# A change to a kernel

A Trainium2 kernel in Tile for eight cores. Each change is traced through the code before it is run; then its result is given, and at the end why.

## The reference

~~~python
import numpy as np
import jax
import jax.numpy as jnp
def _softmax(x, axis=-1):
    return jax.nn.softmax(x, axis=axis)
def _gelu(x):
    return jax.nn.gelu(x, approximate=True)
def _silu(x):
    return jax.nn.silu(x)
def _sigmoid(x):
    return jax.nn.sigmoid(x)
def _layernorm(x, axis=-1, eps=1e-05):
    m = jnp.mean(x, axis=axis, keepdims=True)
    v = jnp.var(x, axis=axis, keepdims=True)
    return (x - m) / jnp.sqrt(v + eps)
def _scatter_add(tgt, idx, src, axis=0):
    return tgt.at[idx].add(src)
def _segment_sum(src, seg, n):
    return jax.ops.segment_sum(src, seg, n)
kernel_name = 'mk_macaron_d1_jaxref_r8_17dc33'
def setup_float32(seed: int=0):
    np.random.seed(seed)
    _w = jnp.asarray
    def _L0_attn_setup():
        import jax, jax.numpy as jnp
        import numpy as np
        B, T, C, R = (8, 128, 128, 64)
        EPS = 1e-05
        key = jax.random.key(0)
        ks = jax.random.split(key, 8)
        x = jax.random.normal(ks[0], (B, T, C), dtype=jnp.float32)
        W_attn = jax.random.normal(ks[1], (3 * C, C), dtype=jnp.float32) * 0.02
        W_proj = jax.random.normal(ks[2], (C, C), dtype=jnp.float32) * 0.02
        lora_attn_A = jax.random.normal(ks[3], (C, R), dtype=jnp.float32) * 0.02
        lora_attn_B = jax.random.normal(ks[4], (R, 3 * C), dtype=jnp.float32) * 0.02
        lora_proj_A = jax.random.normal(ks[5], (C, R), dtype=jnp.float32) * 0.02
        lora_proj_B = jax.random.normal(ks[6], (R, C), dtype=jnp.float32) * 0.02
        bn_gamma = jnp.ones((3 * C,), dtype=jnp.float32)
        bn_beta = jnp.zeros((3 * C,), dtype=jnp.float32)
        return {'x': x, 'W_attn': W_attn, 'W_proj': W_proj, 'lora_attn_A': lora_attn_A, 'lora_attn_B': lora_attn_B, 'lora_proj_A': lora_proj_A, 'lora_proj_B': lora_proj_B, 'bn_gamma': bn_gamma, 'bn_beta': bn_beta}
    _L0_attn_in = _L0_attn_setup()
    def _L0_ffn_setup():
        import jax, jax.numpy as jnp
        import numpy as np
        TOP_K = 8
        NUM_EXPERTS = 32
        HIDDEN = 128
        EXPERT_DIM = 64
        key = jax.random.key(0)
        k1, k2, k3, k4 = jax.random.split(key, 4)
        hidden_states = jax.random.normal(k1, (1, 256, HIDDEN), dtype=jnp.float32)
        gate_w = jax.random.normal(k2, (NUM_EXPERTS, HIDDEN), dtype=jnp.float32) * 0.02
        gate_up_w = jax.random.normal(k3, (NUM_EXPERTS, 2 * EXPERT_DIM, HIDDEN), dtype=jnp.float32) * 0.02
        down_w = jax.random.normal(k4, (NUM_EXPERTS, HIDDEN, EXPERT_DIM), dtype=jnp.float32) * 0.02
        return {'hidden_states': hidden_states, 'gate_w': gate_w, 'gate_up_w': gate_up_w, 'down_w': down_w}
    _L0_ffn_in = _L0_ffn_setup()
    _d = {'L0_attn_x': _L0_attn_in['x'], 'L0_attn_W_attn': _L0_attn_in['W_attn'], 'L0_attn_W_proj': _L0_attn_in['W_proj'], 'L0_attn_lora_attn_A': _L0_attn_in['lora_attn_A'], 'L0_attn_lora_attn_B': _L0_attn_in['lora_attn_B'], 'L0_attn_lora_proj_A': _L0_attn_in['lora_proj_A'], 'L0_attn_lora_proj_B': _L0_attn_in['lora_proj_B'], 'L0_attn_bn_gamma': _L0_attn_in['bn_gamma'], 'L0_attn_bn_beta': _L0_attn_in['bn_beta'], 'L0_ffn_gate_w': _L0_ffn_in['gate_w'], 'L0_ffn_gate_up_w': _L0_ffn_in['gate_up_w'], 'L0_ffn_down_w': _L0_ffn_in['down_w']}
    _x0 = _d['L0_attn_x']
    _d['L0_attn_x'] = jax.random.normal(jax.random.fold_in(jax.random.key(0), 1), (8, 512, 128), dtype=_x0.dtype)
    del _x0
    return _d
def reference_float32(L0_attn_x, L0_attn_W_attn, L0_attn_W_proj, L0_attn_lora_attn_A, L0_attn_lora_attn_B, L0_attn_lora_proj_A, L0_attn_lora_proj_B, L0_attn_bn_gamma, L0_attn_bn_beta, L0_ffn_gate_w, L0_ffn_gate_up_w, L0_ffn_down_w):
    def _L0_attn_ref(x, W_attn, W_proj, lora_attn_A, lora_attn_B, lora_proj_A, lora_proj_B, bn_gamma, bn_beta):
        import jax, jax.numpy as jnp
        import numpy as np
        B, T, C, R = (8, 128, 128, 64)
        EPS = 1e-05
        Bb, Tt, Cc = x.shape
        Wm_attn = W_attn + (lora_attn_A @ lora_attn_B).reshape(W_attn.shape)
        xa = jnp.einsum('btc,dc->btd', x, Wm_attn)
        mean = xa.mean(axis=(0, 1))
        var = xa.var(axis=(0, 1))
        xa = (xa - mean) * jax.lax.rsqrt(var + EPS) * bn_gamma + bn_beta
        q, k, v = jnp.split(xa, 3, axis=-1)
        scale = 1.0 / jnp.sqrt(jnp.asarray(Cc, dtype=x.dtype))
        att = jnp.einsum('btc,bsc->bts', q, k) * scale
        causal = jnp.tril(jnp.ones((Tt, Tt), dtype=bool))
        att = jnp.where(causal[None, :, :], att, -jnp.inf)
        att = jax.nn.softmax(att, axis=-1)
        y = jnp.einsum('bts,bsc->btc', att, v)
        y = jnp.einsum('btc,dc->btd', y, W_proj)
        Wm_proj = W_proj + (lora_proj_A @ lora_proj_B).reshape(W_proj.shape)
        y = jnp.einsum('btc,dc->btd', y, Wm_proj)
        return y
    def _L0_ffn_ref(hidden_states, gate_w, gate_up_w, down_w):
        import jax, jax.numpy as jnp
        import numpy as np
        TOP_K = 8
        NUM_EXPERTS = 32
        HIDDEN = 128
        EXPERT_DIM = 64
        B, S, H = hidden_states.shape
        x = hidden_states.reshape(-1, H)
        logits = x @ gate_w.T
        probs = jax.nn.softmax(logits.astype(jnp.float32), axis=-1)
        top_w, top_idx = jax.lax.top_k(probs, TOP_K)
        top_w = top_w / jnp.sum(top_w, axis=-1, keepdims=True)
        top_w = top_w.astype(x.dtype)
        comb = jnp.sum(jax.nn.one_hot(top_idx, NUM_EXPERTS, dtype=x.dtype) * top_w[..., None], axis=1)
        def body(acc, ws):
            guw, dw, w_e = ws
            gu = x @ guw.T
            g, u = jnp.split(gu, 2, axis=-1)
            y = u * jax.nn.silu(g) @ dw.T
            return (acc + y * w_e[:, None], None)
        init = jnp.zeros_like(x)
        out, _ = jax.lax.scan(body, init, (gate_up_w, down_w, comb.T))
        return out.reshape(B, S, H)
    x = L0_attn_x
    x = x + 0.5 * _L0_ffn_ref(_layernorm(x, axis=-1), L0_ffn_gate_w, L0_ffn_gate_up_w, L0_ffn_down_w)
    x = x + _L0_attn_ref(_layernorm(x, axis=-1), L0_attn_W_attn, L0_attn_W_proj, L0_attn_lora_attn_A, L0_attn_lora_attn_B, L0_attn_lora_proj_A, L0_attn_lora_proj_B, L0_attn_bn_gamma, L0_attn_bn_beta)
    x = x + 0.5 * _L0_ffn_ref(_layernorm(x, axis=-1), L0_ffn_gate_w, L0_ffn_gate_up_w, L0_ffn_down_w)
    return x
_drawn_inputs = setup_float32
def setup_float32(seed=0):
    import zlib
    import numpy as np
    out = dict(_drawn_inputs(seed))
    spreads = {'L0_attn_bn_gamma': (1.0, 0.6), 'L0_attn_bn_beta': (0.0, 0.8)}
    factors = {'L0_attn_W_attn': 5.479,
     'L0_attn_W_proj': 4.777,
     'L0_attn_lora_attn_A': 8.0,
     'L0_attn_lora_attn_B': 8.0,
     'L0_attn_lora_proj_A': 8.0,
     'L0_attn_lora_proj_B': 8.0,
     'L0_ffn_gate_w': 8.0,
     'L0_ffn_gate_up_w': 8.0,
     'L0_ffn_down_w': 8.0}
    for name, (base, spread) in spreads.items():
        noise = np.random.default_rng([zlib.crc32(name.encode()), seed]).standard_normal(out[name].shape)
        drawn = base * np.exp(spread * noise) if base else spread * noise
        out[name] = jnp.asarray(drawn.astype(out[name].dtype))
    for name, factor in factors.items():
        out[name] = (out[name] * factor).astype(out[name].dtype)
    return out
def setup_inputs():
    return {k: jnp.asarray(v).astype(jnp.bfloat16) for k, v in setup_float32(0).items()}
def reference(**inputs):
    out = reference_float32(**{k: v.astype(jnp.float32) for k, v in inputs.items()})
    return jax.tree.map(lambda v: v.astype(jnp.bfloat16), out)
~~~

## The kernel

This version passes the check below. Parts that the changes do not touch are left out, as marked.

~~~python
import concourse.bass as bass
import concourse.tile as tile
from concourse import mybir
from concourse.libnrt import PhysicalAddress, get_dma_mask_from_physical, logical_to_physical_core_id
from concourse.masks import make_identity
F32 = mybir.dt.float32
BF16 = mybir.dt.bfloat16
ALU = mybir.AluOpType
ACT = mybir.ActivationFunctionType
AX = mybir.AxisListType
PSUM = bass.MemoryType.PSUM
EPS = 1e-5
NEG = -1.0e30
P = 128
def input_shard_spec():
    eight = ("core_a", "core_b", "hbm")
    return {"L0_attn_x": (eight, None, None),
            "L0_ffn_gate_up_w": (None, eight, None),
            "L0_ffn_down_w": (None, None, eight)}
def kernel(tc, ins, outs):
    nc = tc.nc
    x_in = ins["L0_attn_x"]
# ... lines 23 to 26 left out
    with ExitStack() as st:
        cst = st.enter_context(tc.sbuf_pool(name="cst", bufs=1))
        wk = st.enter_context(tc.sbuf_pool(name="wk", bufs=1))
        rot = st.enter_context(tc.sbuf_pool(name="rot", bufs=16))
        pg = st.enter_context(tc.tile_pool(name="pg", bufs=2, space=PSUM))
        pu = st.enter_context(tc.tile_pool(name="pu", bufs=2, space=PSUM))
        py = st.enter_context(tc.tile_pool(name="py", bufs=2, space=PSUM))
        pm = st.enter_context(tc.tile_pool(name="pm", bufs=2, space=PSUM))
        x_sb = cst.tile([P, 2, 2, 128], BF16, name="x_sb")
        nc.sync.dma_start(out=x_sb[:].rearrange("p h i c -> p h (i c)"),
                          in_=x_in[0].rearrange("(h p i) c -> p h (i c)", h=2, i=2))
        wgu = cst.tile([P, 2, 2, 128], BF16, name="wgu")
# ... lines 39 to 42 left out
        gate_sb = cst.tile([32, 128], BF16, name="gate_sb")
        nc.sync.dma_start(out=gate_sb[:], in_=ins["L0_ffn_gate_w"][:, :])
        dwn = cst.tile([P, 32, 8], BF16, name="dwn")
        with nc.allow_non_contiguous_dma("short rows"):
            nc.sync.dma_start(out=dwn[:], in_=ins["L0_ffn_down_w"].rearrange("e h d -> h e d"))
        wat = cst.tile([P, 3, 128], BF16, name="wat")
        la = cst.tile([P, 64], BF16, name="la")
        lb = cst.tile([64, 384], BF16, name="lb")
        wpr = cst.tile([P, 128], BF16, name="wpr")
        pa = cst.tile([P, 64], BF16, name="pa")
        pb = cst.tile([64, 128], BF16, name="pb")
        gam = cst.tile([P, 3], BF16, name="gam")
        bet = cst.tile([P, 3], BF16, name="bet")
        def load_attn():
            nc.sync.dma_start(out=wat[:], in_=ins["L0_attn_W_attn"].rearrange("(i j) c -> i j c", j=3))
            nc.sync.dma_start(out=la[:], in_=ins["L0_attn_lora_attn_A"][:, :])
            nc.sync.dma_start(out=lb[:], in_=ins["L0_attn_lora_attn_B"][:, :])
            nc.sync.dma_start(out=wpr[:], in_=ins["L0_attn_W_proj"][:, :])
            nc.sync.dma_start(out=pa[:], in_=ins["L0_attn_lora_proj_A"][:, :])
            nc.sync.dma_start(out=pb[:], in_=ins["L0_attn_lora_proj_B"][:, :])
            with nc.allow_non_contiguous_dma("gamma/beta"):
                nc.sync.dma_start(out=gam[:], in_=ins["L0_attn_bn_gamma"].rearrange("(g p) -> p g", p=P))
                nc.sync.dma_start(out=bet[:], in_=ins["L0_attn_bn_beta"].rearrange("(g p) -> p g", p=P))
        nc.scalar.preload_act_table_set("natural_log_exp_and_others")
        ident = cst.tile([P, 128], BF16, name="ident")
        make_identity(nc, ident[:])
        cmat = cst.tile([P, 128], BF16, name="cmat")
        nc.gpsimd.tensor_scalar_add(cmat[:], ident[:], -1.0 / 128)
        epsb = cst.tile([P, 1], F32, name="epsb")
        nc.gpsimd.memset(epsb[:], EPS)
        mhalf = cst.tile([P, 4], F32, name="mhalf")
        nc.gpsimd.memset(mhalf[:], -0.5)
        identf = cst.tile([P, 128], F32, name="identf")
        msk = cst.tile([P, 2, 2, 128], BF16, name="msk")
        def late_consts():
            nc.gpsimd.tensor_copy(identf[:], ident[:])
            nc.gpsimd.memset(msk[:], 0.0)
            for i in range(2):
                for k in range(2):
                    nc.gpsimd.affine_select(out=msk[:, i, k, :], in_=msk[:, i, k, :], pattern=[[-1, 128]],
                                            compare_op=ALU.is_ge, fill=NEG, base=(0 if k <= i else -1),
                                            channel_multiplier=1)
        wT = [cst.tile([P, 8, 2, 128], BF16, name=f"wT{t}") for t in range(2)]
        dT = cst.tile([P, 8, 2, 128], BF16, name="dT")
        myw = [cst.tile([P, 2, 128], BF16, name=f"myw{t}") for t in range(2)]
        myd = cst.tile([P, 2, 128], BF16, name="myd")
        def prep_w(t, copy):
            ps = (pg, pu)[t].tile([P, 2, 128], BF16, tag="gu"[t], name=f"wt{t}")
            for b in range(2):
                nc.tensor.transpose(ps[:, b, :], wgu[:, t, b, :], ident[:])
            copy(myw[t][:], ps[:])
        pd = pg.tile([P, 2, 128], BF16, tag="g")
        def prep_d_pe():
            dwv = dwn[:].rearrange("h e (k b) -> h b (e k)", k=4)
            for b in range(2):
                nc.tensor.transpose(pd[:, b, :], dwv[:, b, :], ident[:])
        def share(cc, sem, dst, src):
            return cc.remote_dma_broadcast_einops(
                dst[:].rearrange("p r b h -> p r (b h)"), src[:].rearrange("p b h -> p (b h)"),
                remote_sem=sem, repeat="R p f -> S p R f")
        def ln_stats(src, n, nm):
            st6 = wk.tile([P, n, 6], F32, name="st6" + nm)
            mv = wk.tile([P, n, 2], F32, name="mv" + nm)
            for i in range(n):
                nc.vector.bn_stats(out=st6[:, i, :], in_=src[i])
            for i in range(n):
                nc.vector.bn_aggr(out=mv[:, i, :], in_=st6[:, i, :])
            return mv
        def ln_rstd(mv, n, nm, on_act):
            rs = wk.tile([P, n], F32, name="rs" + nm)
            nmr = wk.tile([P, n], F32, name="nmr" + nm)
            if on_act:
                lv = wk.tile([P, n], F32, name="lv" + nm)
                nc.scalar.activation(lv[:], mv[:, :, 1], ACT.Ln, bias=epsb[:])
                nc.scalar.activation(rs[:], lv[:], ACT.Exp, scale=-0.5)
            else:
                ve = wk.tile([P, n], F32, name="ve" + nm)
                nc.vector.tensor_scalar_add(ve[:], mv[:, :, 1], EPS)
                nc.gpsimd.tensor_tensor(rs[:], ve[:], mhalf[:, :n], op=ALU.pow)
            return rs, nmr
        def ln_nmr(mv, rs, nmr):
            nc.vector.scalar_tensor_tensor(nmr[:], mv[:, :, 0], -1.0, rs[:], op0=ALU.mult, op1=ALU.mult)
        def ln_apply(src, mv, rs, nmr, o, zT, nm, engs=("dve", "act")):
            z = wk.tile([P, 2, 128], BF16, name="z" + nm)
            def norm():
                for i in range(2):
                    k = o + i
                    if engs[i] == "act":
                        nc.scalar.activation(z[:, i, :], src[k], ACT.Identity, bias=nmr[:, k:k + 1],
                                             scale=rs[:, k:k + 1])
                    else:
                        eng = nc.vector if engs[i] == "dve" else nc.gpsimd
                        eng.tensor_scalar(z[:, i, :], src[k], mv[:, k, 0:1], rs[:, k:k + 1],
                                          op0=ALU.subtract, op1=ALU.mult)
            pz = []
            def turn():
                pz.append(pm.tile([P, 2, 128], BF16, tag="m", name="pz" + nm))
                for i in range(2):
                    nc.tensor.transpose(pz[0][:, i, :], z[:, i, :], ident[:])
            def keep(copy):
                copy(zT, pz[0][:].rearrange("p i t -> p (i t)"))
            def flip(copy=nc.vector.tensor_copy):
                turn()
                keep(copy)
            flip.turn, flip.keep = turn, keep
            return norm, flip
        gateT = cst.tile([P, 32], BF16, name="gateT")
        gateC = cst.tile([P, 2, 32], BF16, name="gateC")
        def router(n, nm, zTs, gT, use_exp, rs=None):
            r = {}
            def logits():
                r["pl"] = pl = pm.tile([P, n, 32], F32, tag="m", name="pl" + nm)
                for i in range(n):
                    for k, g in enumerate(gT):
                        nc.tensor.matmul(pl[:, i, :], zTs[i // 2][:, (i % 2) * 128:(i % 2 + 1) * 128], g,
                                         start=(k == 0), stop=(k == len(gT) - 1))
            def maxes():
                pl = r["pl"]
                r["m8"] = m8 = wk.tile([P, n, 8], F32, name="m8" + nm)
                r["rep"] = wk.tile([P, n, 32], F32, name="rep" + nm)
                r["lg"] = lg = wk.tile([P, n, 32], F32, name="lg" + nm)
                r["wbs"] = [None] * (n // 2)
                for i in range(n):
                    nc.vector.max(out=m8[:, i, :], in_=pl[:, i, :])
            def shift():
                pl, m8, lg = r["pl"], r["m8"], r["lg"]
                if rs is not None:
                    for i in range(n):
                        nc.vector.tensor_scalar(lg[:, i, :], pl[:, i, :], m8[:, i, 0:1], rs[:, i:i + 1],
                                                op0=ALU.subtract, op1=ALU.mult)
                else:
                    nc.vector.tensor_tensor(lg[:], pl[:], m8[:, :, 0:1].to_broadcast([P, n, 32]), op=ALU.subtract)
            def top8():
                maxes()
                shift()
            def match():
                for i in range(n):
                    nc.vector.match_replace(out=r["rep"][:, i, :], in_to_replace=r["m8"][:, i, :],
                                            in_values=r["pl"][:, i, :], imm_value=NEG)
            def act():
                r["ex"] = ex = wk.tile([P, n, 32], F32, name="ex" + nm)
                if use_exp:
                    r["ins"] = nc.scalar.activation(ex[:], r["lg"][:], ACT.Exp)
                else:
                    r["th"] = th = wk.tile([P, n, 32], F32, name="th" + nm)
                    r["ins"] = nc.scalar.activation(th[:], r["lg"][:], ACT.Tanh, scale=0.5)
            def denom(eng=nc.gpsimd):
                r["dn"] = dn = wk.tile([P, n, 32], F32, name="dn" + nm)
                eng.tensor_scalar(dn[:], r["th"][:], -1.0, 1.0, op0=ALU.mult, op1=ALU.add)
            def quot():
                nc.vector.reciprocal(r["dn"][:], r["dn"][:])
            def numer():
                nc.vector.scalar_tensor_tensor(r["ex"][:], r["th"][:], 1.0, r["dn"][:], op0=ALU.add, op1=ALU.mult)
            def mask():
                ex = r["ex"]
                nc.vector.scalar_tensor_tensor(ex[:], r["rep"][:], 0.1 * NEG, ex[:], op0=ALU.is_lt, op1=ALU.mult)
            def total():
                r["sm"] = sm = wk.tile([P, n], F32, name="sm" + nm)
                nc.vector.tensor_reduce(out=sm[:], in_=r["ex"][:], axis=AX.X, op=ALU.add)
            def inverse():
                nc.vector.reciprocal(r["sm"][:], r["sm"][:])
            def expand(hh):
                r["cbx"] = cbx = wk.tile([P, 2, 32, 4], BF16, name=f"cbx{nm}{hh}")
                for i in range(2):
                    nc.vector.tensor_scalar(cbx[:, i], r["ex"][:, 2 * hh + i].unsqueeze(2).to_broadcast([P, 32, 4]),
                                            r["sm"][:, 2 * hh + i:2 * hh + i + 1], None, op0=ALU.mult)
            def turn(hh):
                r["pw"] = pw = pm.tile([P, 2, 128], BF16, tag="m", name=f"pw{nm}{hh}")
                for i in range(2):
                    nc.tensor.transpose(pw[:, i, :], r["cbx"][:, i].rearrange("p e k -> p (e k)"), ident[:])
            def keep(hh, copy=nc.vector.tensor_copy):
                r["wbs"][hh] = wbc = wk.tile([P, 256], BF16, name=f"wbc{nm}{hh}")
                copy(wbc[:], r["pw"][:].rearrange("p i t -> p (i t)"))
            def spread(hh):
                turn(hh)
                keep(hh)
            return SimpleNamespace(**{k: v for k, v in locals().items() if callable(v)}, r=r)
        def ffn_front(jj, zT, act_u):
            g = pg.tile([P, 2, 256], F32, tag="g")
            u = pu.tile([P, 2, 256], F32, tag="u")
# ... lines 223 to 226 left out
            s = rot.tile([P, 2, 256], BF16, tag="s")
            nc.scalar.activation(s[:], g[:], ACT.Silu)
            if act_u:
                ub = rot.tile([P, 2, 256], BF16, tag="ub")
# ... lines 231 to 233 left out
        def ffn_t(s, u):
            t = rot.tile([P, 2, 256], BF16, tag="t")
            nc.vector.tensor_tensor(t[:], s[:], u[:], op=ALU.mult)
            return t
        def ffn_h(t, wbc, pool_h):
            h = rot.tile([P, 2, 256], BF16, tag="h")
            eng = nc.gpsimd if pool_h else nc.vector
            eng.tensor_tensor(h[:], t[:], wbc[:].unsqueeze(1).to_broadcast([P, 2, 256]), op=ALU.mult)
            return h
        def ffn_y(jj, h, y, first, last):
            for b in range(2):
                for i in range(2):
                    nc.tensor.matmul(y[:, i, :], h[:, b, i * 128:(i + 1) * 128], dT[:, jj, b, :],
                                     start=(first and jj == 0 and b == 0 and i == 0),
                                     stop=last, skip_group_check=True)
        ORDERED = {mybir.EngineType.PE, mybir.EngineType.DVE, mybir.EngineType.Activation}
        ALL4 = ORDERED | {mybir.EngineType.Pool}
        def ffn_stream(zTs, wbs, y, started, hooks, pool_h, act_u, lag, h_from=(0, 0), mid={}, late={}):
            fs, ts, hs = [], [], {}
            for n in range(-1, 20):
                if n < 15:
                    fs.append(ffn_front((n + 1) % 8, zTs[(n + 1) // 8], n + 1 in act_u))
                for f in mid.get(n, ()):
                    f()
                due = [m for m in range(16) if max(m, h_from[m // 8]) + 1 == n and m not in pool_h]
                if n != 15 and 0 <= n < 16:
                    ts.append(ffn_t(*fs[n]))
                for m in due:
                    hs[m] = ffn_h(ts[m], wbs()[m // 8], False)
                if n == 15:
                    ts.append(ffn_t(*fs[n]))
                for f in hooks.get(n, ()):
                    f()
                for m in range(16):
                    if m in pool_h and max(m, h_from[m // 8]) == n:
                        hs[m] = ffn_h(ts[m], wbs()[m // 8], True)
                for f in late.get(n, ()):
                    f()
                for m in range(16):
                    if m + lag[m] == n:
                        ffn_y(m % 8, hs[m], y[m // 8], not started, lag[m] + m == max(lag[k] + k for k in range(m // 8 * 8, m // 8 * 8 + 8)))
        def ffn_list(seq, zTs, wbs, y, started, ops, pool_h, act_u):
            g, u, sv, tv, hv = {}, {}, {}, {}, {}
            names = seq.split()
            down = [[k for k in names if k[0] == "Y" and int(k[1:]) // 8 == h] for h in range(2)]
            for k in names:
                if k in ops:
                    ops[k]()
                    continue
                kind, n = k[0], int(k[1:])
                jj, h = n % 8, n // 8
                if kind in "GU":
                    ps = (pg if kind == "G" else pu).tile([P, 2, 256], F32, tag=kind.lower(), name=f"{kind}{n}")
                    for b in range(2):
                        nc.tensor.matmul(ps[:, b, :], wT[jj % 2][:, 4 * (kind == "U") + jj // 2, b, :], zTs[h],
                                         start=True, stop=True)
                    (g if kind == "G" else u)[n] = ps
                elif kind == "S":
                    sv[n] = rot.tile([P, 2, 256], BF16, tag="s", name="s")
                    nc.scalar.activation(sv[n][:], g[n][:], ACT.Silu)
                elif kind == "B":
                    ub = rot.tile([P, 2, 256], BF16, tag="ub")
                    nc.scalar.copy(ub[:], u[n][:])
                    u[n] = ub
                elif kind == "T":
                    tv[n] = ffn_t(sv[n], u[n])
                elif kind == "H":
                    hv[n] = ffn_h(tv[n], wbs()[h], n in pool_h)
                else:
                    first, last = k == down[h][0] and not started, k == down[h][-1]
                    for b in range(2):
                        for i in range(2):
                            nc.tensor.matmul(y[h][:, i, :], hv[n][:, b, i * 128:(i + 1) * 128], dT[:, jj, b, :],
                                             start=(first and b == 0 and i == 0), stop=last, skip_group_check=True)
        x_t = [x_sb[:, 0, 0, :], x_sb[:, 0, 1, :], x_sb[:, 1, 0, :], x_sb[:, 1, 1, :]]
        xT = wk.tile([P, 512], BF16, name="xT")
        zTa = [wk.tile([P, 256], BF16, name=f"zTa{h}") for h in range(2)]
        ys = [py.tile([P, 2, 128], F32, tag="y", name=f"y1{h}") for h in range(2)]
        warm = pg.tile([P, 128], F32, tag="g", name="warm")
        def busy(n, w=None, cols=128):
            for _ in range(n):
                if w is None:
                    nc.tensor.matmul(warm[:], ident[:], ident[:], start=True, stop=True)
                else:
                    nc.tensor.matmul(w[:, :cols], ident[:], xT[:, :cols], start=True, stop=True)
        order = tc.manual_schedule(engines=ALL4)
        order.__enter__()
        st6 = wk.tile([P, 4, 6], F32, name="st6a")
        mv = wk.tile([P, 4, 2], F32, name="mva")
        busy(3)
        px = pm.tile([P, 4, 128], BF16, tag="m")
# ... lines 325 to 331 left out
        ps = pm.tile([P, 32], BF16, tag="m")
# ... lines 333 to 335 left out
        pc = pu.tile([P, 32], F32, tag="u")
# ... lines 337 to 341 left out
        rs, nmr = ln_rstd(mv, 4, "a", True)
        ln_nmr(mv, rs, nmr)
        r1 = router(4, "a", [xT[:, 0:256], xT[:, 256:512]], [gateC[:, 0, :], gateC[:, 1, :]], True, rs)
        an0, af0 = ln_apply(x_t, mv, rs, nmr, 0, zTa[0][:], "a0")
        an1, af1 = ln_apply(x_t, mv, rs, nmr, 2, zTa[1][:], "a1", ("pool", "pool"))
# ... lines 347 to 353 left out
        nc.vector.tensor_scalar_mul(myd[:], pd[:], 0.5)
        r1.match()
        with tc.collective(replica_groups=groups, shared_outs=[wT[0][:], wT[1][:], dT[:]], sems=3) as cc:
            sems = cc.sems
# ... lines 358 to 362 left out
            late_consts()
            cc.wait_inc(sems[1], incs[1], acquire=[wT[1][:]])
            cc.wait_inc(sems[2], incs[2], acquire=[dT[:]])
        with tc.issue_after(trigger.ins):
            load_attn()
        r1.act()
        ld0 = nc.scalar.preload_act_table_set("silu_and_others")
        for h in range(2):
            nc.tensor.matmul(ys[h][:].rearrange("p i c -> p (i c)"), ident[:],
                             x_sb[:, h].rearrange("p i c -> p (i c)"),
                             start=True, stop=False, skip_group_check=True)
        busy(5)
        af1()
        r1.mask()
        r1.total()
        r1.inverse()
        r1.expand(0)
        wmT = cst.tile([P, 128, 3], BF16, name="wmT")
        wcT = cst.tile([P, 128], BF16, name="wcT")
        wmTf = wmT[:].rearrange("p i j -> p (i j)")
        lpT = cst.tile([64, 2, 128], BF16, name="lpT")
        wmpT = cst.tile([P, 128], BF16, name="wmpT")
        def prep_a0():
            ps = pm.tile([64, 2, 128], BF16, tag="m")
            nc.tensor.transpose(ps[:, 0, :], la[:], ident[:])
            nc.tensor.transpose(ps[:, 1, :], pa[:], ident[:])
            nc.scalar.copy(lpT[:], ps[:])
        def prep_a1():
            ps = pm.tile([P, 3, 128], F32, tag="m")
            for j in range(3):
                nc.tensor.matmul(ps[:, j, :], wat[:, j, :], ident[:], start=True, stop=False)
                nc.tensor.matmul(ps[:, j, :], lb[:, j * 128:(j + 1) * 128], lpT[:, 0, :], start=False, stop=True)
            nc.scalar.copy(wmT[:].rearrange("p i j -> p j i"), ps[:])
        def prep_p1():
            ps = pm.tile([P, 128], F32, tag="m")
            nc.tensor.matmul(ps[:], wpr[:], ident[:], start=True, stop=False)
            nc.tensor.matmul(ps[:], pb[:], lpT[:, 1, :], start=False, stop=True)
            nc.scalar.copy(wmpT[:], ps[:])
        def prep_p2():
            ps = pm.tile([P, 128], F32, tag="m")
            nc.tensor.matmul(ps[:], wpr[:], wmpT[:], start=True, stop=True)
            nc.scalar.copy(wcT[:], ps[:])
        gqk = cst.tile([P, 2], F32, name="gqk")
        gbv = cst.tile([P, 2], F32, name="gbv")
        vp = [wk.tile([P, 2, 130], BF16, name=f"vp{h}") for h in range(2)]
        def prep_bn():
            nc.gpsimd.tensor_tensor(gqk[:, 0:1], gam[:, 0:1], gam[:, 1:2], op=ALU.mult)
            nc.gpsimd.tensor_tensor(gqk[:, 1:2], bet[:, 0:1], gam[:, 1:2], op=ALU.mult)
            nc.gpsimd.tensor_scalar_mul(gqk[:], gqk[:], float(128 ** -0.5))
            nc.gpsimd.tensor_copy(gbv[:, 0:1], gam[:, 2:3])
            nc.gpsimd.tensor_copy(gbv[:, 1:2], bet[:, 2:3])
            for h in range(2):
                nc.gpsimd.memset(vp[h][:, :, 128:129], 1.0)
        xq = wk.tile([P, 512], F32, name="xq")
        xkv = wk.tile([P, 2, 512], BF16, name="xkv")
        bst = wk.tile([P, 3, 2, 6], F32, name="bst")
        zTb = [wk.tile([P, 256], BF16, name=f"zTb{h}") for h in range(2)]
        def project(h, c):
            pool, tag = (((pm, "m"), (pu, "u"), (pu, "u")), ((pg, "g"), (pg, "g"), (pm, "m")))[h][c]
            ps = pool.tile([P, 256], F32, tag=tag, name=f"qkv{h}{c}")
            nc.tensor.matmul(ps[:], wmTf[:, c * 128:(c + 1) * 128], zTb[h][:], start=True, stop=True)
            return ps
        def evacuate(h, c, ps):
            if c == 0:
                nc.scalar.copy(xq[:, h * 256:(h + 1) * 256], ps[:])
            else:
                nc.scalar.copy(xkv[:, c - 1, h * 256:(h + 1) * 256], ps[:])
        def count(h, c, ps):
            nc.vector.bn_stats(out=bst[:, c, h, :], in_=ps[:])
        srcs = [[ys[h][:, i, :] for i in range(2)] for h in range(2)]
        ra = {}
        def ln2a_stats():
            ra["mv"] = ln_stats(srcs[0], 2, "b0")
        def ln2a_rstd():
            ra["rs"] = ln_rstd(ra["mv"], 2, "b0", True)
        def ln2a_norm():
            n, ra["flip"] = ln_apply(srcs[0], ra["mv"], *ra["rs"], 0, zTb[0][:], "b0", ("dve", "dve"))
            n()
        LAG1 = (5, 5, 5, 5, 5, 4, 3, 3, 5, 5, 4, 4, 4, 5, 4, 3)
        ffn_stream([zTa[0][:], zTa[1][:]], lambda: r1.r["wbs"], ys, True, {
            0: [lambda: r1.spread(0)], 2: [lambda: r1.expand(1)], 3: [lambda: r1.spread(1)],
            7: [prep_bn],
            12: [prep_a0],
            13: [ln2a_stats],
            14: [lambda: nc.scalar.preload_act_table_set("natural_log_exp_and_others")],
            16: [ln2a_rstd, prep_a1, ln2a_norm],
        }, (0, 1, 2, 5, 7, 9, 11, 13), (1, 3, 5, 7, 9, 10, 11, 13, 14), LAG1)
        w1 = pg.tile([P, 512], F32, tag="g", name="w1")
        mvb = ln_stats(srcs[1], 2, "b1")
        ra["flip"](nc.scalar.copy)
        busy(3, w1, 512)
        pa_ = [project(0, c) for c in range(3)]
        rsb, nmrb = ln_rstd(mvb, 2, "b1", True)
        nb, fb = ln_apply(srcs[1], mvb, rsb, nmrb, 0, zTb[1][:], "b1", ("dve", "dve"))
        nb()
        for c in range(3):
            count(0, c, pa_[c])
        fb(nc.scalar.copy)
        for c in range(3):
            evacuate(0, c, pa_[c])
        busy(2, w1, 512)
        pb_ = [project(1, c) for c in range(3)]
        for c in range(3):
            count(1, c, pb_[c])
            evacuate(1, c, pb_[c])
        prep_p1()
        prep_p2()
        w2 = pu.tile([P, 512], F32, tag="u", name="w2")
        busy(9, w2, 512)
        every = wk.tile([P, 8, 3, 12], F32, name="every")
        with tc.collective(replica_groups=groups, shared_outs=[every[:]], sems=1) as cc:
            (recv,) = cc.sems
            inc = cc.remote_dma_broadcast_einops(
                every[:].rearrange("p r c s -> p r (c s)"), bst[:].rearrange("p c h s -> p (c h s)"),
                remote_sem=recv, repeat="R p f -> S p R f")
            cc.wait_inc(recv, inc, acquire=[every[:]])
        x1 = [wk.tile([P, 2, 128], F32, name=f"x1{h}") for h in range(2)]
        for h in range(2):
            nc.scalar.copy(x1[h][:], ys[h][:])
        gs = wk.tile([P, 3, 2], F32, name="gs")
        for c in range(2):
            nc.vector.bn_aggr(out=gs[:, c, :], in_=every[:, :, c, :])
        mneg = wk.tile([P, 1], F32, name="mneg")
        nc.vector.tensor_scalar_mul(mneg[:], gs[:, 0, 0:1], -1.0)
        nc.vector.bn_aggr(out=gs[:, 2, :], in_=every[:, :, 2, :])
        var = wk.tile([P, 3], F32, name="var")
        rstd = wk.tile([P, 3], F32, name="rstd")
# ... lines 490 to 492 left out
        qa = wk.tile([P, 1], F32, name="qa")
        nc.vector.scalar_tensor_tensor(qa[:], rstd[:, 0:1], rstd[:, 1:2], gqk[:, 0:1], op0=ALU.mult, op1=ALU.mult)
        qt = wk.tile([P, 1], F32, name="qt")
        nc.vector.tensor_tensor(qt[:], rstd[:, 1:2], gqk[:, 1:2], op=ALU.mult)
        qb = wk.tile([P, 1], F32, name="qb")
        nc.vector.scalar_tensor_tensor(qb[:], mneg[:], qa[:], qt[:], op0=ALU.mult, op1=ALU.add)
        qe = [wk.tile([P, 256], BF16, name=f"qe{h}") for h in range(2)]
        nc.vector.tensor_scalar(qe[0][:], xq[:, 0:256], qa[:], qb[:], op0=ALU.mult, op1=ALU.add)
        nc.scalar.activation(qe[1][:], xq[:, 256:512], ACT.Identity, bias=qb[:], scale=qa[:])
        av = wk.tile([P, 1], F32, name="av")
        nc.gpsimd.tensor_tensor(av[:], rstd[:, 2:3], gbv[:, 0:1], op=ALU.mult)
        wca = wk.tile([P, 128], BF16, name="wca")
        nc.gpsimd.tensor_scalar(wca[:], wcT[:], av[:], None, op0=ALU.mult)
        bv = wk.tile([P, 1], F32, name="bv")
        nc.gpsimd.tensor_scalar(bv[:], gs[:, 2, 0:1], av[:], gbv[:, 1:2], op0=ALU.mult, op1=ALU.subtract)
        bvb = wk.tile([P, 128], BF16, name="bvb")
        nc.gpsimd.tensor_scalar(bvb[:], bv[:].to_broadcast([P, 128]), -1.0, None, op0=ALU.mult)
        x2 = [wk.tile([P, 2, 128], F32, name=f"x2{h}") for h in range(2)]
        at = [{} for _ in range(4)]
        spool = ((pg, "g"), (pg, "g"), (pu, "u"), (pu, "u"))
        def a_scores(k):
            h, i = k // 2, k % 2
            n = 256 * (h + 1)
            pool, tag = spool[k]
            at[k]["ss"] = ss = pool.tile([P, 512], F32, tag=tag, name=f"ss{k}")
            nc.tensor.matmul(ss[:, :n], qe[h][:, i * 128:(i + 1) * 128], xkv[:, 0, :n], start=True, stop=False)
            nc.tensor.matmul(ss[:, n - 256:n], ident[:], msk[:, i].rearrange("p k t -> p (k t)"),
                             start=False, stop=True)
        def a_max(k):
            n = 256 * (k // 2 + 1)
            at[k]["nm"] = nm = wk.tile([P, 1], F32, name=f"nm{k}")
            nc.vector.tensor_reduce(out=nm[:], in_=at[k]["ss"][:, :n], axis=AX.X, op=ALU.max, negate=True)
        def a_exp(k):
            n = 256 * (k // 2 + 1)
            at[k]["p"] = p = wk.tile([P, 512], BF16, name=f"p{k}")
            nc.scalar.activation(p[:, :n], at[k]["ss"][:, :n], ACT.Exp, bias=at[k]["nm"][:])
        def a_flip(k):
            n = 256 * (k // 2 + 1)
            pool, tag = spool[k]
            at[k]["pp"] = pp = pool.tile([P, 512], BF16, tag=tag, name=f"pp{k}")
            for b in range(n // 128):
                nc.tensor.transpose(pp[:, b * 128:(b + 1) * 128], at[k]["p"][:, b * 128:(b + 1) * 128], ident[:])
        def a_copy(k, copy):
            n = 256 * (k // 2 + 1)
            at[k]["pT"] = pT = wk.tile([P, 512], BF16, name=f"pT{k}")
            copy(pT[:, :n], at[k]["pp"][:, :n])
        def a_out(k):
            n = 256 * (k // 2 + 1)
            at[k]["po"] = po = pm.tile([P, 130], F32, tag="m", name=f"po{k}")
            for b in range(n // 128):
                nc.tensor.matmul(po[:, :129], at[k]["pT"][:, b * 128:(b + 1) * 128], vp[b // 2][:, b % 2, :129],
                                 start=(b == 0), stop=(b == n // 128 - 1))
        def a_recip(k):
            at[k]["ri"] = ri = wk.tile([P, 1], F32, name=f"ri{k}")
            nc.vector.reciprocal(ri[:], at[k]["po"][:, 128:129])
        def a_norm(k):
            if "ri" not in at[k]:
                a_recip(k)
            po, ri = at[k]["po"], at[k]["ri"]
            nc.vector.scalar_tensor_tensor(x2[k // 2][:, k % 2, :], po[:, 0:128], ri[:], x1[k // 2][:, k % 2, :],
                                           op0=ALU.mult, op1=ALU.add)
        vcopy = nc.vector.tensor_copy
        zTc = [wk.tile([P, 256], BF16, name=f"zTc{h}") for h in range(2)]
        src2 = [[x2[h][:, i, :] for i in range(2)] for h in range(2)]
        w3 = py.tile([P, 512], F32, tag="y", name="w3")
# ... lines 558 to 562 left out
        pv = pm.tile([P, 4, 128], F32, tag="m")
# ... lines 564 to 584 left out
        x2b = wk.tile([P, 2, 128], BF16, name="x2b")
        nc.scalar.copy(x2b[:], x2[0][:])
        a_copy(2, nc.scalar.copy)
        px2 = pm.tile([P, 2, 128], BF16, tag="m")
# ... lines 589 to 591 left out
        x2T = wk.tile([P, 256], BF16, name="x2T")
        mvc = ln_stats(src2[0], 2, "c0")
        vcopy(x2T[:], px2[:].rearrange("p i t -> p (i t)"))
        rsc = wk.tile([P, 2], F32, name="rsc0")
        lvc = wk.tile([P, 2], F32, name="lvc0")
# ... lines 597 to 606 left out
        def ln3b_aggr():
            rb["mv"] = mv3 = wk.tile([P, 2, 2], F32, name="mvc1")
            for i in range(2):
                nc.vector.bn_aggr(out=mv3[:, i, :], in_=rb["st"][:, i, :])
        def ln3b_stats():
            rb["st"] = wk.tile([P, 2, 6], F32, name="st6c1")
            for i in range(2):
                nc.vector.bn_stats(out=rb["st"][:, i, :], in_=src2[1][i])
        def ln3b_var():
            rb["ve"] = wk.tile([P, 2], F32, name="vec1")
            nc.vector.tensor_scalar_add(rb["ve"][:], rb["mv"][:, :, 1], EPS)
        def ln3b_pow():
            rb["rs"] = wk.tile([P, 2], F32, name="rsc1")
            nc.gpsimd.tensor_tensor(rb["rs"][:], rb["ve"][:], mhalf[:, :2], op=ALU.pow)
        def ln3b_norm():
            n, rb["flip"] = ln_apply(src2[1], rb["mv"], rb["rs"], None, 0, zTc[1][:], "c1", ("dve", "dve"))
            n()
        wb2 = [None, None]
        res = [wk.tile([P, 256], BF16, name=f"res{h}") for h in range(2)]
        allr = [wk.tile([P, 8, 256], BF16, name=f"allr{h}") for h in range(2)]
        c1 = router(2, "c1", [zTc[1][:]], [gateT[:]], False)
        nc.gpsimd.memset(allr[1][:], 0.0)
        y2 = [py.tile([P, 2, 128], F32, tag="y", name=f"y2{h}") for h in range(2)]
        def result(h):
            nc.vector.tensor_tensor(res[h][:], x2[h][:].rearrange("p i c -> p (i c)"),
                                    y2[h][:].rearrange("p i c -> p (i c)"), op=ALU.add)
        def send(h):
            return cc.remote_dma_broadcast_einops(allr[h][:], res[h][:], remote_sem=cc.sems[h],
                                                  repeat="R p f -> S p R f")
        def store(h, inc):
            cc.wait_inc(cc.sems[h], inc, acquire=[allr[h][:]])
            nc.sync.dma_start(
                out=out.rearrange("r (h p i) c -> h p r (i c)", h=2, i=2)[h], in_=allr[h][:])
# ... lines 640 to 647 left out
        stages = dict(
            exp0=c0.act, load=lambda: nc.scalar.preload_act_table_set("silu_and_others"),
            zA=nf, fA=ff.turn, cA=lambda: ff.keep(vcopy),
            f3=lambda: a_flip(3), copy3=lambda: a_copy(3, nc.scalar.copy), match0=c0.match, mask0=c0.mask,
            total0=c0.total, inv0=c0.inverse, x0=lambda: c0.expand(0), pw0=lambda: c0.turn(0),
            wbc0=lambda: c0.keep(0, nc.scalar.copy),
# ... lines 654 to 662 left out
        with tc.collective(replica_groups=groups, shared_outs=[allr[0][:], allr[1][:]], sems=2) as cc:
# ... lines 664 to 668 left out
          for arm in tc.SwitchCoreId([mybir.EngineType.Pool], n=512):
# ... lines 670 to 672 left out
              if rank == 0:
                  nc.gpsimd.tensor_copy(allr[1][:, 0, :], res[1][:])
                  cc.wait_inc(cc.sems[1], sum(bin(m).count("1") for m in masks[1:]), acquire=[allr[1][:]])
              else:
                  to = PhysicalAddress.from_phys(cores[0], node_id=arm.node_id_4)
# ... lines 678 to 681 left out
~~~

## The check

Each version is built for the chip and then run in the instruction-level simulator with its race detector on. The run must end, and the outputs must be finite and agree with the reference within bounds. A version can fail by a data race, a semaphore race, a deadlock, NaN or inf, wrong values, a read of memory that it has not written, or a refusal by the build. The simulator fills memory that was never written with NaN and refuses most reads of bytes that still belong to an earlier tile. Tile gives a tile its slot at its first write; tiles of one tag take their slots in the order in which the code first writes them, while other ready work may be reordered; a deadlock over slots is found when the kernel is built.

## Change 1, to the kernel above

~~~diff
--- before.py
+++ after.py
@@ -72,16 +72,15 @@
         nc.gpsimd.memset(epsb[:], EPS)
         mhalf = cst.tile([P, 4], F32, name="mhalf")
         nc.gpsimd.memset(mhalf[:], -0.5)
-        identf = cst.tile([P, 128], F32, name="identf")
         msk = cst.tile([P, 2, 2, 128], BF16, name="msk")
-        def late_consts():
-            nc.gpsimd.tensor_copy(identf[:], ident[:])
-            nc.gpsimd.memset(msk[:], 0.0)
-            for i in range(2):
-                for k in range(2):
-                    nc.gpsimd.affine_select(out=msk[:, i, k, :], in_=msk[:, i, k, :], pattern=[[-1, 128]],
-                                            compare_op=ALU.is_ge, fill=NEG, base=(0 if k <= i else -1),
-                                            channel_multiplier=1)
+        def mask_part(n):
+            if n == 0:
+                nc.gpsimd.memset(msk[:], 0.0)
+                return
+            i, k = (n - 1) // 2, (n - 1) % 2
+            nc.gpsimd.affine_select(out=msk[:, i, k, :], in_=msk[:, i, k, :], pattern=[[-1, 128]],
+                                    compare_op=ALU.is_ge, fill=NEG, base=(0 if k <= i else -1),
+                                    channel_multiplier=1)
         wT = [cst.tile([P, 8, 2, 128], BF16, name=f"wT{t}") for t in range(2)]
         dT = cst.tile([P, 8, 2, 128], BF16, name="dT")
         myw = [cst.tile([P, 2, 128], BF16, name=f"myw{t}") for t in range(2)]
@@ -360,7 +359,6 @@
             incs.append(share(cc, sems[2], dT, myd))
             trigger = cc.last_trigger
             cc.wait_inc(sems[0], incs[0], acquire=[wT[0][:]])
-            late_consts()
             cc.wait_inc(sems[1], incs[1], acquire=[wT[1][:]])
             cc.wait_inc(sems[2], incs[2], acquire=[dT[:]])
         with tc.issue_after(trigger.ins):
@@ -372,27 +370,21 @@
                              x_sb[:, h].rearrange("p i c -> p (i c)"),
                              start=True, stop=False, skip_group_check=True)
         busy(5)
-        af1()
-        r1.mask()
-        r1.total()
-        r1.inverse()
-        r1.expand(0)
         wmT = cst.tile([P, 128, 3], BF16, name="wmT")
         wcT = cst.tile([P, 128], BF16, name="wcT")
         wmTf = wmT[:].rearrange("p i j -> p (i j)")
         lpT = cst.tile([64, 2, 128], BF16, name="lpT")
         wmpT = cst.tile([P, 128], BF16, name="wmpT")
+        pw_ = {}
         def prep_a0():
-            ps = pm.tile([64, 2, 128], BF16, tag="m")
+            pw_["a0"] = ps = pm.tile([64, 2, 128], BF16, tag="m", name="wa0")
             nc.tensor.transpose(ps[:, 0, :], la[:], ident[:])
             nc.tensor.transpose(ps[:, 1, :], pa[:], ident[:])
-            nc.scalar.copy(lpT[:], ps[:])
         def prep_a1():
-            ps = pm.tile([P, 3, 128], F32, tag="m")
+            pw_["a1"] = ps = pm.tile([P, 3, 128], F32, tag="m", name="wa1")
             for j in range(3):
                 nc.tensor.matmul(ps[:, j, :], wat[:, j, :], ident[:], start=True, stop=False)
                 nc.tensor.matmul(ps[:, j, :], lb[:, j * 128:(j + 1) * 128], lpT[:, 0, :], start=False, stop=True)
-            nc.scalar.copy(wmT[:].rearrange("p i j -> p j i"), ps[:])
         def prep_p1():
             ps = pm.tile([P, 128], F32, tag="m")
             nc.tensor.matmul(ps[:], wpr[:], ident[:], start=True, stop=False)
@@ -417,54 +409,75 @@
         xkv = wk.tile([P, 2, 512], BF16, name="xkv")
         bst = wk.tile([P, 3, 2, 6], F32, name="bst")
         zTb = [wk.tile([P, 256], BF16, name=f"zTb{h}") for h in range(2)]
+        ps_ = {}
         def project(h, c):
-            pool, tag = (((pm, "m"), (pu, "u"), (pu, "u")), ((pg, "g"), (pg, "g"), (pm, "m")))[h][c]
-            ps = pool.tile([P, 256], F32, tag=tag, name=f"qkv{h}{c}")
+            pool, tag = ((pm, "m"), ((pg, "g"), (pg, "g"), (pu, "u"))[c])[h]
+            ps_[h, c] = ps = pool.tile([P, 256], F32, tag=tag, name=f"qkv{h}{c}")
             nc.tensor.matmul(ps[:], wmTf[:, c * 128:(c + 1) * 128], zTb[h][:], start=True, stop=True)
-            return ps
-        def evacuate(h, c, ps):
-            if c == 0:
-                nc.scalar.copy(xq[:, h * 256:(h + 1) * 256], ps[:])
+        def evacuate(h, c):
+            dst = xq[:, h * 256:(h + 1) * 256] if c == 0 else xkv[:, c - 1, h * 256:(h + 1) * 256]
+            nc.scalar.copy(dst, ps_[h, c][:])
+        def count(h, c):
+            nc.vector.bn_stats(out=bst[:, c, h, :], in_=ps_[h, c][:])
+        st2, mv2, ve2, rs2, nm2, zb = ([wk.tile([P] + d, t, name=f"{q}{h}") for h in range(2)] for q, d, t in (
+            ("st2", [2, 6], F32), ("mv2", [2, 2], F32), ("ve2", [2], F32), ("rs2", [2], F32), ("nm2", [2], F32),
+            ("zb", [2, 128], BF16)))
+        def stats2(h):
+            for i in range(2):
+                nc.vector.bn_stats(out=st2[h][:, i, :], in_=ys[h][:, i, :])
+        def aggr2(h):
+            for i in range(2):
+                nc.vector.bn_aggr(out=mv2[h][:, i, :], in_=st2[h][:, i, :])
+        def var2(h):
+            nc.vector.tensor_scalar_add(ve2[h][:], mv2[h][:, :, 1], EPS)
+        def rstd2(h, on_pool):
+            if on_pool:
+                nc.gpsimd.tensor_tensor(rs2[h][:], ve2[h][:], mhalf[:, :2], op=ALU.pow)
             else:
-                nc.scalar.copy(xkv[:, c - 1, h * 256:(h + 1) * 256], ps[:])
-        def count(h, c, ps):
-            nc.vector.bn_stats(out=bst[:, c, h, :], in_=ps[:])
-        srcs = [[ys[h][:, i, :] for i in range(2)] for h in range(2)]
-        ra = {}
-        def ln2a_stats():
-            ra["mv"] = ln_stats(srcs[0], 2, "b0")
-        def ln2a_rstd():
-            ra["rs"] = ln_rstd(ra["mv"], 2, "b0", True)
-        def ln2a_norm():
-            n, ra["flip"] = ln_apply(srcs[0], ra["mv"], *ra["rs"], 0, zTb[0][:], "b0", ("dve", "dve"))
-            n()
-        LAG1 = (5, 5, 5, 5, 5, 4, 3, 3, 5, 5, 4, 4, 4, 5, 4, 3)
-        ffn_stream([zTa[0][:], zTa[1][:]], lambda: r1.r["wbs"], ys, True, {
-            0: [lambda: r1.spread(0)], 2: [lambda: r1.expand(1)], 3: [lambda: r1.spread(1)],
-            7: [prep_bn],
-            12: [prep_a0],
-            13: [ln2a_stats],
-            14: [lambda: nc.scalar.preload_act_table_set("natural_log_exp_and_others")],
-            16: [ln2a_rstd, prep_a1, ln2a_norm],
-        }, (0, 1, 2, 5, 7, 9, 11, 13), (1, 3, 5, 7, 9, 10, 11, 13, 14), LAG1)
-        w1 = pg.tile([P, 512], F32, tag="g", name="w1")
-        mvb = ln_stats(srcs[1], 2, "b1")
-        ra["flip"](nc.scalar.copy)
-        busy(3, w1, 512)
-        pa_ = [project(0, c) for c in range(3)]
-        rsb, nmrb = ln_rstd(mvb, 2, "b1", True)
-        nb, fb = ln_apply(srcs[1], mvb, rsb, nmrb, 0, zTb[1][:], "b1", ("dve", "dve"))
-        nb()
-        for c in range(3):
-            count(0, c, pa_[c])
-        fb(nc.scalar.copy)
-        for c in range(3):
-            evacuate(0, c, pa_[c])
-        busy(2, w1, 512)
-        pb_ = [project(1, c) for c in range(3)]
-        for c in range(3):
-            count(1, c, pb_[c])
-            evacuate(1, c, pb_[c])
+                nc.scalar.activation(ve2[h][:], mv2[h][:, :, 1], ACT.Ln, bias=epsb[:])
+                nc.scalar.activation(rs2[h][:], ve2[h][:], ACT.Exp, scale=-0.5)
+        def shift2(h):
+            ln_nmr(mv2[h], rs2[h], nm2[h])
+        def norm2(h, i, on_act):
+            if on_act:
+                nc.scalar.activation(zb[h][:, i, :], ys[h][:, i, :], ACT.Identity, bias=nm2[h][:, i:i + 1],
+                                     scale=rs2[h][:, i:i + 1])
+            else:
+                nc.vector.tensor_scalar(zb[h][:, i, :], ys[h][:, i, :], mv2[h][:, i, 0:1], rs2[h][:, i:i + 1],
+                                        op0=ALU.subtract, op1=ALU.mult)
+        def turn2(h):
+            ps_[h, "z"] = ps = pm.tile([P, 2, 128], BF16, tag="m", name=f"pzb{h}")
+            for i in range(2):
+                nc.tensor.transpose(ps[:, i, :], zb[h][:, i, :], ident[:])
+        def keep2(h, copy):
+            copy(zTb[h][:], ps_[h, "z"][:].rearrange("p i t -> p (i t)"))
+        SEQ1 = (
+            "mask f1 U4 tot G4 S4 G6 c1 inv x0 U6 x1 pw0 a0 G3 msk0 S6 T4 G13 wbc0 U3 H4 pw1 S3 T6 S13 G1 S1 "
+            "T3 U13 G2 S2 T13 U1 G7 T1 S7 U2 H3 G12 Y4 S12 T2 U7 H6 wbc1 G8 S8 T7 U12 Y3 G5 U10 T12 a0c G10 "
+            "H1 U5 H13 Y6 S5 G0 S10 Y13 H12 B10 S0 G14 S14 H2 T5 U0 U14 B14 H7 T10 T0 Y12 G11 Y7 H5 S11 H0 "
+            "T14 U11 U8 B11 T8 T11 G15 Y5 H10 H8 S15 G9 U15 U9 S9 H14 B9 Y0 T15 Y1 Y8 Y10 Y14 Y2 T9 H11 load "
+            "bnp Y11 H15 H9 Y15 st0 msk1 ag0 Y9 st1 rs0 ag1 a1 nz00 rs1 nz01 a1c nz10 nz11 fz0 cz0 msk2 fz1 "
+            "msk3 cz1 pq0 pk1 nq0 eq0 msk4 pv1 nk1 pv0 nv1 ek1 nv0 pk0 ev1 pq1 nq1 ev0 eq1 nk0 ek0 ")
+        stages = dict(
+            f1=af1.turn, c1=lambda: af1.keep(nc.vector.tensor_copy), mask=r1.mask, tot=r1.total, inv=r1.inverse,
+            x0=lambda: r1.expand(0), x1=lambda: r1.expand(1), pw0=lambda: r1.turn(0), pw1=lambda: r1.turn(1),
+            wbc0=lambda: r1.keep(0, nc.scalar.copy), wbc1=lambda: r1.keep(1, nc.scalar.copy),
+            bnp=prep_bn, a0=prep_a0, a0c=lambda: nc.scalar.copy(lpT[:], pw_["a0"][:]), a1=prep_a1,
+            a1c=lambda: nc.scalar.copy(wmT[:].rearrange("p i j -> p j i"), pw_["a1"][:]),
+            load=lambda: nc.scalar.preload_act_table_set("natural_log_exp_and_others"))
+        for n in range(5):
+            stages[f"msk{n}"] = lambda n=n: mask_part(n)
+        for h in range(2):
+            stages.update({f"st{h}": lambda h=h: stats2(h), f"ag{h}": lambda h=h: aggr2(h),
+                           f"ve{h}": lambda h=h: var2(h), f"rs{h}": lambda h=h: rstd2(h, (0, 0)[h]),
+                           f"nm{h}": lambda h=h: shift2(h), f"fz{h}": lambda h=h: turn2(h),
+                           f"cz{h}": lambda h=h: keep2(h, (nc.scalar.copy, nc.vector.tensor_copy)[h])})
+            for i in range(2):
+                stages[f"nz{h}{i}"] = lambda h=h, i=i: norm2(h, i, ((0, 0), (0, 0))[h][i])
+            for c, k in enumerate("qkv"):
+                stages.update({f"p{k}{h}": lambda h=h, c=c: project(h, c), f"n{k}{h}": lambda h=h, c=c: count(h, c),
+                               f"e{k}{h}": lambda h=h, c=c: evacuate(h, c)})
+        ffn_list(SEQ1, [zTa[0][:], zTa[1][:]], lambda: r1.r["wbs"], ys, True, stages, (1, 3, 4, 5, 6, 10, 11, 12, 14), (9, 10, 11, 14))
         prep_p1()
         prep_p2()
         w2 = pu.tile([P, 512], F32, tag="u", name="w2")
~~~

### Trace

1. The diff, in order.
 - `identf` and `late_consts` go. `mask_part(n)` splits the same Pool memset and four `affine_select` calls on `msk`.
 - `late_consts()` leaves the collective. `af1()`, `mask`, `total`, `inverse` and `expand(0)` leave their place before the stream.
 - `prep_a0` and `prep_a1` lose their ACT copies, which become stages `a0c` and `a1c`. They use PSUM tag "m".
 - `project` changes tags: half 0 all "m", half 1 "g", "g", "u". `evacuate` and `count` read `ps_[h, c]`.
 - New SBUF lists `st2, mv2, ve2, rs2, nm2, zb`, and stages for the second layernorm.
 - `ffn_stream` with hooks is replaced by `ffn_list(SEQ1, ...)`. `w1` and its `busy` calls go.

2. `msk`: do all five pieces run, memset first? `msk0`, `msk1`, `msk2`, `msk3`, `msk4` stand in that order in `SEQ1`. n=1 gives (0,0), n=2 (0,1), n=3 (1,0), n=4 (1,1). The lambda binds `n=n`. `a_scores` is defined and called after `ffn_list`, so its reads see a full mask. Closed. No printed line reads `identf`. Left-out lines might name it, and nothing printed settles that.

3. Does every token resolve? The non-letter-number tokens (`mask f1 tot c1 inv x0 x1 pw0 a0 msk0 wbc0 pw1 wbc1 a0c load bnp st0 ag0 rs0 a1 nz00 a1c fz0 cz0 pq0 nq0 eq0` and their partners) are keys of `stages`. `ops` is tested before `kind`, so none reaches `int(k[1:])`. The Y tokens for half 0 are Y4, Y3, Y6, Y7, Y5, Y0, Y1, Y2; for half 1 Y13, Y12, Y8, Y10, Y14, Y11, Y15, Y9. That is eight each, so every expert is added once.

4. Slots of tag "g" (two). First writes run G4, G6, G3, G13, G1, G2, G7, G12, G8, G5, G10, G0, G14, G11, G15, G9, pk1, pq1. G3 needs S4, which is already written. G13 needs S6, which is before it. In the middle, G8 needs S7 and G5 needs S12, both earlier. G0 follows S5 directly. G9 needs S11. pk1 needs S15 and pq1 needs S9. Every release precedes its claimant in the listed order, so the ordered queues have no cycle here.

5. Slots of tag "u". First writes run U4, U6, U3, U13, U1, U2, U7, U12, U10, U5, U0, U14, U11, U8, U15, U9, pv1. U3 follows T4; U13 follows T6; U7 follows T1; U10 follows T7; U5 follows T12; U0 follows B10; U14 follows T5; U11 and U8 follow B14 and T0; U15 and U9 follow B11 and T8. pv1 follows T15 and B9. No deadlock.

6. Slots of tag "m". First writes: pz of a1 (`f1`), pw0, wa0, pw1, wa1, pzb0, pzb1, qkv00, then pv0, pk0. wa0 takes the slot freed by `c1`. pw1 comes after `wbc0` has read pw0. wa0 stays until `a0c`, and nothing claims "m" between pw1 and `a1`. pzb1 follows `a1c`; qkv00 follows `cz0`; pv0 follows `cz1`; pk0 follows `nq0` and `eq0`. In `SEQ1` the rotating SBUF tags have 16 buffers for at most 16 tiles each. Closed by the order of the tokens.

7. Do `ys` reads wait for the last Y? `st0` stands after Y2, the last of half 0, and only Y9 of half 1 follows. `st1` stands after Y9. The groups were opened by the printed identity matmuls, and `started` is True, so no further `start` clears them. Nothing wrong here.

8. Layernorm: `rs0` runs `activation(ve2..., ACT.Ln, bias=epsb[:])`, then Exp. `ag0` wrote `mv2` before it. `load` activates the set with both functions, and S9, the last Silu, precedes `load`. `norm2` has `on_act` 0 everywhere, so `nm2`, never written, is never read. `zb` is written in both columns before `turn2`. `wmT` is copied by `a1c` before `pq0`. `lpT` is copied by `a0c` before `a1`. All reads have writers.

9. Router: which tile does `pw0` transpose? `expand(hh)` does `r["cbx"] = cbx = wk.tile(..., name=f"cbx{nm}{hh}")`. The tiles are distinct, but the dictionary key is one. `turn(hh)` reads `r["cbx"][:, i]`, without `hh`. The old order was `expand(0)`, `spread(0)`, `expand(1)`, `spread(1)`, so each turn saw its own tile. `SEQ1` has `x0 U6 x1 pw0`. Hence:
 - `x0`: `r["cbx"]` is cbxa0, from `ex` columns 0 and 1.
 - `x1`: `r["cbx"]` becomes cbxa1, from columns 2 and 3.
 - `pw0`: transposes cbxa1 into pwa0.
 - `wbc0`: `wbs[0]` holds half 1's combination weights.
 - `pw1`, `wbc1`: again cbxa1, into `wbs[1]`, correct.
Nothing reassigns `r["cbx"]` between `x1` and `pw0`: U6 touches only PSUM, and c0, c1 are other routers with their own `r`.

10. Does this matter numerically? H4, H3, H6, H1 and the other half-0 H steps multiply by `wbs()[0]`. Tokens of half 0 thus get the top-8 experts and weights of the matching tokens of half 1. Gate weights are multiplied by 8 in the setup, and routing depends on the token, so the experts chosen differ. The first FFN's output for 256 of 512 tokens per core is wrong, and batch-norm statistics and attention carry it further. All these values were written and are finite, and Tile orders reads of cbxa1 after its write, so no race or NaN arises from this.

11. `pw`'s single key, by the same question: `pw0`, `wbc0`, `pw1`, `wbc1` alternate, so `r["pw"]` is right each time. `wbs()[0]` is set before H4 and `wbs()[1]` before H13.

12. Engines: `H` on Pool reads `t` and `wbc`, both SBUF, and `mask_part` writes SBUF. The Trainium skill's PSUM page bars GpSimd from PSUM, and no new Pool operand is there. `ffn_front` is left out and no longer used by this stream.

13. Weighing: the slot orders close and no new operand is illegal on the printed lines. The overwritten `r["cbx"]` is certain on every schedule, since it is settled while the Python code runs. The forecast is finite outputs that miss the reference. The remaining doubt is an unseen use of a removed name, which would stop the build instead.

Verdict before the run: it gives wrong values (chance of passing: 3 in 100).

### Result

The version gave wrong values.

~~~text
AssertionError: relative error 6.021952e-01 > 2e-2
assert 0.6021952092319393 < 0.02
~~~

## Trying a fix

Step 9 found it: `x0 U6 x1 pw0` makes `turn(0)` transpose cbxa1, so `wbs[0]` is wrong, and step 10 carries that to the relative error 6.021952e-01 above 2e-2. The repair must key `cbx` by `hh`; that keeps the order of `SEQ1`, unlike moving a token.

~~~diff
--- before.py
+++ after.py
@@ -202,5 +202,5 @@
                 nc.vector.reciprocal(r["sm"][:], r["sm"][:])
             def expand(hh):
-                r["cbx"] = cbx = wk.tile([P, 2, 32, 4], BF16, name=f"cbx{nm}{hh}")
+                r["cbx", hh] = cbx = wk.tile([P, 2, 32, 4], BF16, name=f"cbx{nm}{hh}")
                 for i in range(2):
                     nc.vector.tensor_scalar(cbx[:, i], r["ex"][:, 2 * hh + i].unsqueeze(2).to_broadcast([P, 32, 4]),
@@ -209,5 +209,5 @@
                 r["pw"] = pw = pm.tile([P, 2, 128], BF16, tag="m", name=f"pw{nm}{hh}")
                 for i in range(2):
-                    nc.tensor.transpose(pw[:, i, :], r["cbx"][:, i].rearrange("p e k -> p (e k)"), ident[:])
+                    nc.tensor.transpose(pw[:, i, :], r["cbx", hh][:, i].rearrange("p e k -> p (e k)"), ident[:])
             def keep(hh, copy=nc.vector.tensor_copy):
                 r["wbs"][hh] = wbc = wk.tile([P, 256], BF16, name=f"wbc{nm}{hh}")
~~~

`pw0` now reads cbxa0 and `pw1` reads cbxa1, whatever stands between them. Both tiles already had their own names, so no space is added and no instruction moves. The single `pw` key stays right because each turn is kept before the next. What remains is a left-out line that reads `r["cbx"]`, or a second numerical fault hidden under the large error; both look unlikely, so a pass is expected. Chance of passing: 94 in 100.

The patched version passed the check.

The pass confirms the keyed tile and shows no second fault within the check; the patched version was not run on a chip. The patch cures the fault, with no added ordering and nothing given up. "The repair must key `cbx` by `hh`" is too strong: `pw0` before `x1` in `SEQ1` would also give `turn(0)` its own tile. `r["pw"]` has the same single-key shape, harmless in the printed `SEQ1`; it can be keyed too.

## Why change 1 failed

The deciding rule comes from the code: a Python dictionary entry is looked up while the instruction is built, so an overwritten key puts the wrong tile into the operand itself. No schedule and no wait can change that. A chip would execute the same wrong operand, so it would be harmed too (not run).

The kernel before the change was protected by its order: `r1.expand(0)`, `r1.spread(0)`, `r1.expand(1)`, `r1.spread(1)`.

The trace in hindsight. Step 9 decided it, by following the key `r["cbx"]`; step 10 carried it to 256 of 512 tokens. Recounted: eight Y per half, the "g", "u" and "m" slot orders, and `wbs` set before H4 and H13. Step 9 misplaces `U6`: it stands between `x0` and `x1`, with nothing between `x1` and `pw0`, and its matmuls also read SBUF; the conclusion of that step holds. Step 12 calls `ffn_front` left out, though only some of its lines are.

Step 2 left open an unseen read of `identf`. The build reached the numeric comparison, and the patched version passes without `identf`, so that doubt is settled. Its pass also supports steps 4 to 6 on slots.

To carry over. When a change moves helper calls into a new order, check every dictionary entry passed between helpers: if a second call of the producer can overwrite the entry before the last lookup meant for the first call, either give the key the index that the tile's name carries or keep those lookups before the second call.
